# Ordering of the per-piece gate table between its tile-by-tile build and the expert-output accumulation on the Vector engine

A Trainium2 kernel in raw Bass, reviewed for correctness before it was run.

## The reference

~~~python
import numpy as np
import jax
import jax.numpy as jnp
def _softmax(x, axis=-1):
    return jax.nn.softmax(x, axis=axis)
def _gelu(x):
    return jax.nn.gelu(x, approximate=True)
def _silu(x):
    return jax.nn.silu(x)
def _sigmoid(x):
    return jax.nn.sigmoid(x)
def _layernorm(x, axis=-1, eps=1e-05):
    m = jnp.mean(x, axis=axis, keepdims=True)
    v = jnp.var(x, axis=axis, keepdims=True)
    return (x - m) / jnp.sqrt(v + eps)
def _scatter_add(tgt, idx, src, axis=0):
    return tgt.at[idx].add(src)
def _segment_sum(src, seg, n):
    return jax.ops.segment_sum(src, seg, n)
kernel_name = 'mk_perceiver_d1_seqx_r8_c4ef7a'
def setup_inputs(seed: int=0):
    np.random.seed(seed)
    _w = jnp.asarray
    def _rec_inputs():
        import jax
        import jax.numpy as jnp
        _rk = jax.random.key(seed)
        x = -0.0002928 + 1 * jax.random.normal(jax.random.fold_in(_rk, 1), (32, 64, 128), jnp.float32)
        _lenS = 64 - jax.random.randint(jax.random.fold_in(_rk, 7), (32,), 0, max(1, 64 // 4) + 1, jnp.int32)
        _lenS2 = 128 - jax.random.randint(jax.random.fold_in(_rk, 8), (32,), 0, max(1, 128 // 4) + 1, jnp.int32)
        _ctx_1024P = jax.random.normal(jax.random.fold_in(_rk, 11), (32, 16, 128), jnp.float32)
        _ctx_1024c = jax.random.dirichlet(jax.random.fold_in(_rk, 511), 0.3 * jnp.ones((16,), jnp.float32), (32, 128))
        _ctx_1024t = jnp.einsum('bsk,bkd->bsd', _ctx_1024c, _ctx_1024P)
        _ctx_1024t = _ctx_1024t * jax.lax.rsqrt(jnp.mean(jnp.square(_ctx_1024t)) + 1e-12) * 0.953939
        ctx_1024 = -1.39393e-06 + 0.999914 * (_ctx_1024t + 0.3 * jax.random.normal(jax.random.fold_in(_rk, 611), (32, 128, 128), jnp.float32))
        _validS = jnp.arange(64)[None, :] < _lenS[:, None]
        _validS2 = jnp.arange(128)[None, :] < _lenS2[:, None]
        _causal = jnp.tril(jnp.ones((64, 64), dtype=bool))
        mask_SxS2_ik0 = jnp.where(jnp.broadcast_to(_validS2[0:1, :], (64, 128)), 0, 1).astype(jnp.int32)
        return (x, ctx_1024, mask_SxS2_ik0)
    x, ctx_1024, mask_SxS2_ik0 = _rec_inputs()
    def _L0_xattn_setup():
        import jax, jax.numpy as jnp
        import numpy as np
        B, S, D, H = (2, 256, 128, 16)
        HD = D // H
        DENSITY = 0.1
        key = jax.random.key(seed)
        ks = jax.random.split(key, 12)
        scale = 0.02
        inp = {'query': jax.random.normal(ks[0], (B, S, D), jnp.float32), 'key': jax.random.normal(ks[1], (B, S, D), jnp.float32), 'value': jax.random.normal(ks[2], (B, S, D), jnp.float32)}
        m = jax.random.uniform(ks[3], (S, S)) < DENSITY
        m = m.at[jnp.arange(S), jnp.arange(S)].set(True)
        inp['mask'] = m.astype(jnp.int32)
        inp['Wq'] = jax.random.normal(ks[4], (D, D), jnp.float32) * scale
        inp['bq'] = jax.random.normal(ks[5], (D,), jnp.float32) * scale
        inp['Wk'] = jax.random.normal(ks[6], (D, D), jnp.float32) * scale
        inp['bk'] = jax.random.normal(ks[7], (D,), jnp.float32) * scale
        inp['Wv'] = jax.random.normal(ks[8], (D, D), jnp.float32) * scale
        inp['bv'] = jax.random.normal(ks[9], (D,), jnp.float32) * scale
        inp['Wo'] = jax.random.normal(ks[10], (D, D), jnp.float32) * scale
        inp['bo'] = jax.random.normal(ks[11], (D,), jnp.float32) * scale
        return inp
    _L0_xattn_all = _L0_xattn_setup()
    _L0_xattn_in = {k: v for k, v in _L0_xattn_all.items() if k in ('Wq', 'bq', 'Wk', 'bk', 'Wv', 'bv', 'Wo', 'bo')}
    del _L0_xattn_all
    def _L0_attn_setup():
        import jax, jax.numpy as jnp
        import numpy as np
        D_MODEL = 128
        D_HIDDEN = 32
        key = jax.random.key(seed)
        ks = jax.random.split(key, 10)
        B, T = (4, 512)
        s = lambda fan_in: 1.0 / np.sqrt(fan_in)
        return {'x': jax.random.normal(ks[0], (B, T, D_MODEL), dtype=jnp.float32), 'A': jnp.log(jnp.arange(1, D_HIDDEN + 1, dtype=jnp.float32)), 'Wb': jax.random.uniform(ks[1], (D_MODEL, D_HIDDEN), jnp.float32, -s(D_MODEL), s(D_MODEL)), 'bb': jax.random.uniform(ks[2], (D_HIDDEN,), jnp.float32, -s(D_MODEL), s(D_MODEL)), 'Wc': jax.random.uniform(ks[3], (D_HIDDEN, D_MODEL), jnp.float32, -s(D_HIDDEN), s(D_HIDDEN)), 'bc': jax.random.uniform(ks[4], (D_MODEL,), jnp.float32, -s(D_HIDDEN), s(D_HIDDEN)), 'Wd': jax.random.uniform(ks[5], (D_MODEL, D_MODEL), jnp.float32, -s(D_MODEL), s(D_MODEL)), 'bd': jax.random.uniform(ks[6], (D_MODEL,), jnp.float32, -s(D_MODEL), s(D_MODEL)), 'Wdelta': jax.random.uniform(ks[7], (D_MODEL, D_HIDDEN), jnp.float32, -s(D_MODEL), s(D_MODEL)), 'bdelta': jax.random.uniform(ks[8], (D_HIDDEN,), jnp.float32, -s(D_MODEL), s(D_MODEL))}
    _L0_attn_all = _L0_attn_setup()
    _L0_attn_in = {k: v for k, v in _L0_attn_all.items() if k in ('A', 'Wb', 'bb', 'Wc', 'bc', 'Wd', 'bd', 'Wdelta', 'bdelta')}
    del _L0_attn_all
    def _L0_ffn_setup():
        import jax, jax.numpy as jnp
        import numpy as np
        B, S, D, FF, E, L = (8, 256, 128, 512, 16, 4)
        def _unipool_layer(xt, router, W1, W2):
            logits = xt @ router
            probs = jax.nn.softmax(logits, axis=-1)
            w = jnp.max(probs, axis=-1)
            idx = jnp.argmax(probs, axis=-1)
            def body(acc, params):
                w1, w2, i = params
                h = jax.nn.silu(xt @ w1) @ w2
                sel = jnp.where(idx == i, w, 0.0)
                return (acc + sel[:, None] * h, None)
            out, _ = jax.lax.scan(body, jnp.zeros_like(xt), (W1, W2, jnp.arange(W1.shape[0])))
            return out
        key = jax.random.key(seed)
        k0, k1, k2, k3 = jax.random.split(key, 4)
        x = jax.random.normal(k0, (B, S, D), dtype=jnp.float32)
        routers = jax.random.normal(k1, (L, D, E), dtype=jnp.float32) * 0.02
        W1 = jax.random.normal(k2, (E, D, FF), dtype=jnp.float32) * 0.02
        W2 = jax.random.normal(k3, (E, FF, D), dtype=jnp.float32) * 0.02
        return {'x': x, 'routers': routers, 'W1': W1, 'W2': W2}
    _L0_ffn_all = _L0_ffn_setup()
    _L0_ffn_in = {k: v for k, v in _L0_ffn_all.items() if k in ('routers', 'W1', 'W2')}
    del _L0_ffn_all
    return {'x': x, 'ctx_1024': ctx_1024, 'mask_SxS2_ik0': mask_SxS2_ik0, 'L0_xattn_Wq': _L0_xattn_in['Wq'], 'L0_xattn_bq': _L0_xattn_in['bq'], 'L0_xattn_Wk': _L0_xattn_in['Wk'], 'L0_xattn_bk': _L0_xattn_in['bk'], 'L0_xattn_Wv': _L0_xattn_in['Wv'], 'L0_xattn_bv': _L0_xattn_in['bv'], 'L0_xattn_Wo': _L0_xattn_in['Wo'], 'L0_xattn_bo': _L0_xattn_in['bo'], 'L0_attn_A': _L0_attn_in['A'], 'L0_attn_Wb': _L0_attn_in['Wb'], 'L0_attn_bb': _L0_attn_in['bb'], 'L0_attn_Wc': _L0_attn_in['Wc'], 'L0_attn_bc': _L0_attn_in['bc'], 'L0_attn_Wd': _L0_attn_in['Wd'], 'L0_attn_bd': _L0_attn_in['bd'], 'L0_attn_Wdelta': _L0_attn_in['Wdelta'], 'L0_attn_bdelta': _L0_attn_in['bdelta'], 'L0_ffn_routers': _L0_ffn_in['routers'], 'L0_ffn_W1': _L0_ffn_in['W1'], 'L0_ffn_W2': _L0_ffn_in['W2']}
def reference(x, ctx_1024, mask_SxS2_ik0, L0_xattn_Wq, L0_xattn_bq, L0_xattn_Wk, L0_xattn_bk, L0_xattn_Wv, L0_xattn_bv, L0_xattn_Wo, L0_xattn_bo, L0_attn_A, L0_attn_Wb, L0_attn_bb, L0_attn_Wc, L0_attn_bc, L0_attn_Wd, L0_attn_bd, L0_attn_Wdelta, L0_attn_bdelta, L0_ffn_routers, L0_ffn_W1, L0_ffn_W2):
    import jax
    import jax.numpy as jnp
    def _L0_xattn_ref(query, key, value, mask, Wq, bq, Wk, bk, Wv, bv, Wo, bo):
        import jax, jax.numpy as jnp
        import numpy as np
        B, S, D, H = (2, 256, 128, 16)
        HD = D // H
        DENSITY = 0.1
        b = query.shape[0]
        q = (query @ Wq + bq).reshape(b, -1, H, HD).transpose(0, 2, 1, 3)
        k = (key @ Wk + bk).reshape(b, -1, H, HD).transpose(0, 2, 1, 3)
        v = (value @ Wv + bv).reshape(b, -1, H, HD).transpose(0, 2, 1, 3)
        keep = mask.astype(bool)
        scores = jnp.einsum('bhsd,bhtd->bhst', q, k) / jnp.sqrt(jnp.asarray(HD, q.dtype))
        neg = jnp.finfo(scores.dtype).min
        scores = jnp.where(keep[None, None], scores, neg)
        w = jax.nn.softmax(scores, axis=-1)
        w = jnp.where(keep[None, None], w, jnp.asarray(0, w.dtype))
        out = jnp.einsum('bhst,bhtd->bhsd', w, v)
        out = out.transpose(0, 2, 1, 3).reshape(b, -1, D)
        return out @ Wo + bo
    def _L0_attn_ref(x, A, Wb, bb, Wc, bc, Wd, bd, Wdelta, bdelta):
        import jax, jax.numpy as jnp
        import numpy as np
        D_MODEL = 128
        D_HIDDEN = 32
        delta = jax.nn.softplus(jnp.einsum('btc,ch->bth', x, Wdelta) + bdelta)
        A_log = -jax.nn.softplus(A)
        A_bar_log = delta * A_log
        B_bar = delta * (jnp.einsum('btc,ch->bth', x, Wb) + bb)
        A_log_cum = jnp.clip(jnp.cumsum(A_bar_log, axis=1), -20.0, 20.0)
        A_log_cum_shifted = jnp.concatenate([jnp.zeros_like(A_log_cum[:, :1, :]), A_log_cum[:, :-1, :]], axis=1)
        B_shift = B_bar * jnp.exp(-A_log_cum_shifted)
        h = jnp.exp(A_log_cum) * jnp.cumsum(B_shift, axis=1)
        out = jnp.einsum('bth,hc->btc', h, Wc) + bc + jnp.einsum('btc,cd->btd', x, Wd) + bd
        return out
    def _L0_ffn_ref(x, routers, W1, W2):
        import jax, jax.numpy as jnp
        import numpy as np
        B, S, D, FF, E, L = (8, 256, 128, 512, 16, 4)
        def _unipool_layer(xt, router, W1, W2):
            logits = xt @ router
            probs = jax.nn.softmax(logits, axis=-1)
            w = jnp.max(probs, axis=-1)
            idx = jnp.argmax(probs, axis=-1)
            def body(acc, params):
                w1, w2, i = params
                h = jax.nn.silu(xt @ w1) @ w2
                sel = jnp.where(idx == i, w, 0.0)
                return (acc + sel[:, None] * h, None)
            out, _ = jax.lax.scan(body, jnp.zeros_like(xt), (W1, W2, jnp.arange(W1.shape[0])))
            return out
        b, s, d = x.shape
        xt = x.reshape(-1, d)
        def step(carry, router):
            return (_unipool_layer(carry, router, W1, W2), None)
        xt, _ = jax.lax.scan(step, xt, routers)
        return xt.reshape(b, s, d)
    x = x + _L0_xattn_ref(_layernorm(x, axis=-1), ctx_1024, ctx_1024, mask_SxS2_ik0, L0_xattn_Wq, L0_xattn_bq, L0_xattn_Wk, L0_xattn_bk, L0_xattn_Wv, L0_xattn_bv, L0_xattn_Wo, L0_xattn_bo)
    x = x + _L0_attn_ref(_layernorm(x, axis=-1), L0_attn_A, L0_attn_Wb, L0_attn_bb, L0_attn_Wc, L0_attn_bc, L0_attn_Wd, L0_attn_bd, L0_attn_Wdelta, L0_attn_bdelta)
    x = x + _L0_ffn_ref(_layernorm(x, axis=-1), L0_ffn_routers, L0_ffn_W1, L0_ffn_W2)
    return x
_drawn_inputs = setup_inputs
def setup_inputs(seed=0):
    import zlib
    import numpy as np
    out = dict(_drawn_inputs(seed))
    spreads = {}
    factors = {}
    for name, (base, spread) in spreads.items():
        noise = np.random.default_rng([zlib.crc32(name.encode()), seed]).standard_normal(out[name].shape)
        drawn = base * np.exp(spread * noise) if base else spread * noise
        out[name] = jnp.asarray(drawn.astype(out[name].dtype))
    for name, factor in factors.items():
        out[name] = (out[name] * factor).astype(out[name].dtype)
    return out
~~~

## The kernel before

This version failed with a data race:

~~~text
RaceCondition: Single-core race (core 0)
READ(wpiece) without proper synchronization with prior op WRITE(wpiece) which is DVE instruction #340, but this READ is only synchronized with DVE instructions through #338.
Prior Instruction I-14709 : DVE TensorScalarPtr wait:S[pieces_weighed]>=1 out=[dt.float32@wpiece_set:[[32, 128], [1, 32]]] in=[dt.float32@curT_set+513:[[2048, 128], [16, 32]], dt.float32@xin_set+261:[[2112, 128], [1, 1]], dt.float32@wpiece_set:[[32, 128], [1, 32]]] op0=AluOpType.mult reverse0=False op1=AluOpType.add reverse1=False apply_transpose=False is_tensor_scalar_addr=False is_scalar_tensor_tensor=True is_tensor_tensor_scan=False negate_second_output=False  update:S[pieces_weighed]++1
Current Instruction I-14721 : DVE TensorScalarPtr out=[dt.float32@sums0_set:R[DVE_tmp_14719][[2368, 128], [1, 144]]] in=[dt.float32@bank6_set:[[512, 128], [1, 144]], dt.float32@wpiece_set:[[32, 128], [1, 1]], dt.float32@sums0_set:R[DVE_tmp_14719][[2368, 128], [1, 144]]] op0=AluOpType.mult reverse0=False op1=AluOpType.add reverse1=False apply_transpose=False is_tensor_scalar_addr=False is_scalar_tensor_tensor=True is_tensor_tensor_scan=False negate_second_output=False  update:S[y_ready]++1
~~~

Parts that the change does not touch are left out, as marked.

~~~python
from contextlib import ExitStack
import concourse.bass as bass
from concourse import mybir
P = 128
F32 = mybir.dt.float32
BF16 = mybir.dt.bfloat16
I32 = mybir.dt.int32
ACT = mybir.ActivationFunctionType
ALU = mybir.AluOpType
AX = mybir.AxisListType.X
EPS = 1e-5
MASKED = -1e30
HEADS = 16
def ds(start, size):
    return bass.ds(start, size)
def perceiver_block(nc, x, ctx, mask, Wq, bq, Wk, bk, Wv, bv, Wo, bo, A, Wb, bb, Wc, bc, Wd, bd,
                    Wdelta, bdelta, routers, W1, W2, out):
    B, S, D = x.shape
    T = ctx.shape[1]
    HD = D // HEADS
    H = A.shape[0]
    L, _, E = routers.shape
    FF = W1.shape[2]
    N = B * S
    NT = N // P
    BT = P // S
    NG = P // H
    GT = NT // NG
    GW = GT * P
    PIECES = NT + E - 1
    PC = 32
    FC = FF // P
    FIRST = 4
    ADDED = NT - 6
    PARTS = [(0, 4), (4, 7), (7, 10), (10, 13), (13, 16)]
    HALVES = [(0, 8), (8, 16)]
# ... lines 37 to 39 left out
    ROW = 132
    LG = E
    WW = LG + D
    OLD, GATE, ID = D, D + 1, D + 2
    region = nc.dram_tensor("expert_rows", (E * N, ROW), F32, kind="Internal").ap()
    token_rows = nc.dram_tensor("token_rows", (N, ROW), F32, kind="Internal").ap()
# ... lines 46 to 49 left out
    with ExitStack() as stack:
        def sb(name, shape, dt=F32):
            return stack.enter_context(nc.sbuf_tensor(name, shape, dt))
        def sem(name):
            return stack.enter_context(nc.semaphore(name))
        banks = [stack.enter_context(nc.psum_tensor(f"bank{i}", [P, 512], F32)) for i in range(8)]
# ... lines 56 to 140 left out
        names = """x_first_loaded x_loaded w_loaded later_loaded w1_loaded w2_loaded stored rows_stored
# ... lines 142 to 146 left out
            yrow_consts region_cleared y_zeroed ids_ready logits_done rmax_early rmax_ready ex_ready oh_ready rank_done
            place_ready source_ready pieces_ready pieces_weighed scattered x2_stored zeros_ready gates_ready rank_mm oht_ready inv_in carried_ready inv_done token_ready out_row out_scattered
            nmax_ready xo_ready rden_ready rstd_ready
            waited_alone w2T_mm w2T_evac slot_mm slot_evac slot_ready xT_mm xT_evac w1_staged h_mm tanh_done h_ready y_mm y_ready
            """.split()
        s = dict(zip(names, [sem(n) for n in names]))
# ... lines 153 to 166 left out
        W_ATT = 16 * len(attention_weights)
        W_LATER = 16 * len(later_weights)
# ... lines 169 to 185 left out
        def piece_steps(step):
            for i in range(PIECES + 2):
                step(i)
        def entry(table, piece, engine, most):
# ... lines 190 to 235 left out
        def _(pool):
# ... lines 237 to 364 left out
            def finish_rows():
# ... lines 366 to 370 left out
                for t in range(ADDED, NT):
                    pool.wait_ge(s["y_ready"], (L - 1) * PIECES + t)
                    g.indirect_dma_start(
                        out=yrows[0][:, t, 0:D], out_offset=None, in_=out_rows,
                        in_offset=bass.IndirectOffsetOnAxis(ap=token_i[:, t:t + 1], axis=0)) \
                        .then_inc(x2_gathered[t], 16)
                for t in range(ADDED):
                    pool.wait_ge(s["y_ready"], (L - 1) * PIECES + t + E)
                    g.indirect_dma_start(
                        out=out_rows, out_offset=bass.IndirectOffsetOnAxis(ap=token_i[:, t:t + 1], axis=0),
# ... lines 381 to 402 left out
        def _(act):
# ... lines 404 to 547 left out
            def one_layer(layer):
                routes = layer + 1 < L
                act.wait_ge(s["pieces_ready"], layer + 1)
                def step(i):
                    if i < PIECES:
                        e = entry(piece_expert, i, mybir.EngineType.Activation, E - 1)
                        if i >= 2:
                            act.wait_ge(s["h_mm"], layer * PIECES + (i - 1))
                        a.copy(w1_piece[:, i % 2, :], w1[:, ds(e * FF, FF)]).then_inc(s["w1_staged"], 1)
                    if i < NT:
                        act.wait_ge(s["xT_mm"], layer * NT + (i + 1))
                        a.copy(xT[:, i * P:(i + 1) * P], banks[i % 2][:, 0:P]).then_inc(s["xT_evac"], 1)
                    if 0 <= i - 1 < PIECES:
                        j = i - 1
                        act.wait_ge(s["h_mm"], layer * PIECES + (j + 1))
                        if j >= 2:
                            act.wait_ge(s["h_ready"], layer * PIECES + (j - 1))
                        a.activation(th[:, j % 2, :], banks[2 + j % 2][:, :], ACT.Tanh, scale=0.5) \
                            .then_inc(s["tanh_done"], 1)
# ... lines 567 to 580 left out
        def _(pe):
# ... lines 582 to 632 left out
            def transpose_probs(t, r):
# ... lines 634 to 638 left out
                elif r == 1:
                    if t + 3 < NT:
                        pe.wait_ge(s["a_evac"], t + 4)
                    else:
                        pe.wait_ge(s["v_evac"], min(t + 2, NT))
                elif r == 2:
                    pe.wait_ge(s["pt_evac_dve"], 2 * t + 1)
# ... lines 646 to 668 left out
            def project_out(t, u):
                pe.wait_ge(s["attn_ready"], t + 1)
                if t >= 1:
                    pe.wait_ge(s["x_updated"], t)
                pe.wait_ge(s["qk_evac"], min(t + 4, NT))
                mm(banks[7][:, 3 * P:4 * P], attnT[:, u, :], wo[:], start=True, stop=True) \
                    .then_inc(s["wo_done"], 1)
# ... lines 676 to 844 left out
            def one_layer(layer):
# ... lines 846 to 848 left out
                def count(j):
                    return layer * PIECES + j
                tile_of = [entry(piece_tile, 0, mybir.EngineType.PE, NT - 1)]
                def transpose_x(i):
# ... lines 853 to 858 left out
                def step(i):
                    if i != 1:
                        transpose_x(i)
                    if layer == 0 and i == 0:
                        fold(E - 3)
                    if 0 <= i - 1 < PIECES:
                        j = i - 1
                        if j < NT:
# ... lines 867 to 870 left out
                        for c in range(FC):
                            last = mm(banks[2 + j % 2][:, c * P:(c + 1) * P],
                                      w1_piece[:, j % 2, c * P:(c + 1) * P], xT[:, ds(tile_of[j] * P, P)],
                                      start=True, stop=True)
                            if c == 1 and i < PIECES:
                                tile_of.append(entry(piece_tile, i, mybir.EngineType.PE, NT - 1))
                        last.then_inc(s["h_mm"], 1)
# ... lines 878 to 881 left out
                    elif i in (1, 2):
                        stay_warm(banks[7], 3)
                    if 0 <= i - 2 < PIECES:
                        j = i - 2
                        e = entry(piece_expert, j, mybir.EngineType.PE, E - 1)
                        pe.wait_ge(s["h_ready"], count(j + 1))
                        if j >= 2:
                            pe.wait_ge(s["y_ready"], count(j - 1))
                        elif layer == 0 and j == 0:
                            pe.wait_ge(s["slot_evac"], E)
# ... lines 892 to 908 left out
        def _(dve):
# ... lines 910 to 928 left out
            def invert_std(n, tiles):
                dve.wait_ge(s["sqrt_ready"], n)
                v.reciprocal(rstd[:, tiles], rstd[:, tiles]).then_inc(s["rstd_ready"], 1)
                dve.wait_ge(s["rstd_ready"], n)
            def normalise_even_quarters(into):
                v.scalar_tensor_tensor(offset[:], mean[:], -1.0, rstd[:], ALU.mult, ALU.mult) \
                    .then_inc(s["offset_ready"], 1)
                for q in (0, 2):
                    for t in range(4 * q, 4 * q + 4):
                        last = normalise(into[:, t, 0:D], t)
                    last.then_inc(s["ln_even"], 1)
            def normalise(out, t):
                return v.tensor_scalar(out, xs[:, ds(t, 1), :].rearrange("p a d -> p (a d)"),
                                       mean[:, ds(t, 1)],
                                       rstd[:, ds(t, 1)], ALU.subtract, ALU.mult)
            dve.wait_ge(s["x_first_loaded"], 16)
            for t in range(FIRST):
                tile_stats(t)
            finish_stats(1, FIRST, slice(0, FIRST))
            def make_masks():
                dve.wait_ge(s["consts_pool"], 3)
                v.tensor_reduce(out=own_head[:], in_=head_of[:].rearrange("p (g j) -> p j g", j=4), axis=AX,
                                op=ALU.add).then_inc(s["consts_dve"], 1)
                dve.wait_ge(s["w_loaded"], W_ATT)
                for b in range(BT):
                    v.tensor_copy(bvr2[:, b * D:(b + 1) * D], bvr[:])
                v.tensor_scalar(mask_bias[:], mask_i[:], 0.0, MASKED, ALU.is_equal, ALU.mult)
                link(v.tensor_scalar(keep[:], mask_i[:], 0.0, None, ALU.not_equal))
                v.tensor_reduce(out=keep_any[:], in_=keep[:], axis=AX, op=ALU.max).then_inc(s["consts_dve"], 1)
            def values_evac(t, u):
                dve.wait_ge(s["v_done"], t + 1)
                if t >= 3:
                    dve.wait_ge(s["od_done"], t - 2)
                v.tensor_tensor(vm[:, t % 3, :, :].rearrange("p n (j x) -> p n j x", x=40)[:, :, :, 0:HD],
                                banks[5][:, 0:BT * D].rearrange("p (n j d) -> p n j d", j=4, d=HD),
                                bvr2[:].rearrange("p (n j d) -> p n j d", j=4, d=HD), ALU.add) \
                    .then_inc(s["v_evac"], 1)
            def scores_max(t, r, first):
                dve.wait_ge(scored[r], t + 1)
                if not first:
                    dve.wait_ge(s["exp_done"], 4 * (t - 1) + r + 1)
                v.tensor_reduce(out=nmax[:, r, :], in_=banks[r][:, :].rearrange("p (k t) -> p k t", k=4),
                                axis=AX, op=ALU.max, negate=True).then_inc(s["nmax_ready"], 1)
            def evac_inputs(t, u):
                dve.wait_ge(s["tr_done"], t + 1)
                if t >= 2:
                    dve.wait_ge(s["v_done"], t - 1)
                    dve.wait_ge(s["qk_done"], t - 1)
                v.tensor_copy(aT[:, u, :], banks[5][:, 0:3 * P]).then_inc(s["a_evac"], 1)
            def evac_pt(t, r):
                dve.wait_ge(s["pt_done"], 4 * t + r + 1)
                if t >= 1:
                    dve.wait_ge(s["od_done"], t)
                v.tensor_copy(ppT[:, r, :], banks[4 + r][:, :]).then_inc(s["pt_evac_dve"], 1)
            def attention_out(t, u):
                dve.wait_ge(s["od_done"], t + 1)
                if t >= 2:
                    dve.wait_ge(s["wo_done"], t - 1)
                v.reciprocal(rden[:], banks[6][:, P:2 * P]).then_inc(s["rden_ready"], 1)
                dve.wait_ge(s["rden_ready"], t + 1)
                v.tensor_tensor(attnT[:, u, :], banks[6][:, 0:P], rden[:], ALU.mult).then_inc(s["attn_ready"], 1)
            def residual(t, u):
                xt = xs[:, ds(t, 1), :].rearrange("p a d -> p (a d)")
                dve.wait_ge(s["xo_ready"], t + 1)
                dve.wait_ge(s["wo_done"], t + 1)
                v.scalar_tensor_tensor(xt, banks[7][:, 3 * P:4 * P], keep_any[:, 0:1], xt, ALU.mult, ALU.add) \
                    .then_inc(s["x_updated"], 1)
                dve.wait_ge(s["x_updated"], t + 1)
                tile_stats(t)
            def tile(t, u, first, last):
                if t >= 2:
                    attention_out(t - 2, u)
                scores_max(t, 0, first)
                scores_max(t, 1, first)
                if not last:
                    values_evac(t + 1, 1 - u)
                scores_max(t, 2, first)
                scores_max(t, 3, first)
                if t + 3 < NT:
                    evac_inputs(t + 3, 1 - u)
                if t >= 2:
                    residual(t - 2, u)
                evac_pt(t, 0)
                evac_pt(t, 1)
            invert_std(1, slice(0, FIRST))
            evac_inputs(0, 0)
            evac_inputs(1, 1)
            make_masks()
            values_evac(0, 0)
            evac_inputs(2, 0)
            dve.wait_ge(s["x_loaded"], 16)
            for t in range(FIRST, NT):
                tile_stats(t)
            finish_stats(2, NT, slice(FIRST, NT))
            invert_std(2, slice(FIRST, NT))
            each_tile(tile)
            attention_out(NT - 2, 0)
            residual(NT - 2, 0)
            attention_out(NT - 1, 1)
            residual(NT - 1, 1)
            dve.wait_ge(s["later_loaded"], W_LATER)
            dve.wait_ge(s["consts_late"], 2)
            link(v.tensor_tensor(bcr[:], bcr[:], bdr[:], ALU.add))
            finish_stats(3, 2 * NT, slice(0, NT))
            invert_std(3, slice(0, NT))
            normalise_even_quarters(cur)
            for q in (0, 2):
                dve.wait_ge(s["t_done"], q + 1)
                v.tensor_copy(curT[:, q * 512:(q + 1) * 512], banks[q][:, :]).then_inc(s["t_evac"], 1)
            dve.wait_ge(s["scan_abs"], 1)
            link(v.tensor_scalar(sA[:], banks[4][:, :], bdl4[:, 0:1], 0.0, ALU.add, ALU.max))
            link(v.tensor_scalar(a_tmp[:, 3:4], a4[:], 0.0, None, ALU.max))
            dve.wait_ge(s["scan_soft"], 1)
            link(v.tensor_tensor(a4[:], a_tmp[:, 2:3], a_tmp[:, 3:4], ALU.add))
            link(v.tensor_tensor(sA[:], sA[:], sC[:], ALU.add))
            link(v.tensor_scalar(sB[:], sA[:], a4[:, 0:1], -1.0, ALU.mult, ALU.mult))
            link(v.tensor_tensor_scan(sD[:], not_first[:], sB[:], 0.0, ALU.mult, ALU.add))
            v.tensor_scalar(sD[:], sD[:], -20.0, 20.0, ALU.max, ALU.min).then_inc(s["scan_cum"], 1)
            dve.wait_ge(s["scan_mm"], 2)
            v.scalar_tensor_tensor(sB[:], banks[5][:, :], bb4[:, 0:1], sA[:], ALU.add, ALU.mult) \
                .then_inc(s["scan_b"], 1)
            dve.wait_ge(s["scan_b"], 1)
            dve.wait_ge(s["scan_exp"], 1)
            link(v.tensor_tensor(sB[:].rearrange("p (b t) -> p b t", t=S),
                                 sB[:].rearrange("p (b t) -> p b t", t=S), decay[:, :, 0:S], ALU.mult))
            link(v.tensor_tensor_scan(sC[:], not_first[:], sB[:], 0.0, ALU.mult, ALU.add))
            dve.wait_ge(s["scan_exp"], 2)
            v.tensor_tensor(sC[:], sC[:], sA[:], ALU.mult).then_inc(s["scan_h"], 1)
            for q in range(4):
                dve.wait_ge(s["x2_ready"], q + 1)
                for t in range(4 * q, 4 * q + 4):
                    tile_stats(t)
            finish_stats(4, 3 * NT, slice(0, NT))
            invert_std(4, slice(0, NT))
            normalise_even_quarters(yrows[1])
            def by_expert(ap):
                return ap.rearrange("p (k e) -> p k e", e=E)
            def over_e(ap, n):
                return ap.unsqueeze(2).broadcast_to([P, n, E])
            def over_k(ap, n):
                return ap.unsqueeze(1).broadcast_to([P, n, E])
            def largest(r, b, early=0):
                a, z = parts(r)[b]
                if b == len(PARTS) - 1:
                    a, z = (a, z - 1) if early else (z - 1, z)
                if r == 0:
                    dve.wait_ge(s["logits_done"], z)
                    logits = by_expert(logits_bank[b][:, experts(a, z)])
                else:
                    dve.wait_ge(s["y_ready"], (r - 1) * PIECES + z - 1 + E)
                    logits = sums[(r + 1) % 2][:, a:z, 0:LG]
                last = v.tensor_reduce(out=nmx[:, a:z], in_=logits, axis=AX, op=ALU.max, negate=True)
                if r == 0:
                    link(last)
                    last = v.tensor_tensor(by_expert(ex[:, experts(a, z)]), logits, over_e(nmx[:, a:z], z - a), ALU.add)
                last.then_inc(s["rmax_early" if early else "rmax_ready"], 1)
            def choose(r, b):
                a, z = parts(r)[b]
                n, cols = z - a, experts(a, z)
                dve.wait_ge(s["ex_ready"], nth_part(r, b))
                link(v.tensor_reduce(out=mx[:, a:z], in_=by_expert(ex[:, cols]), axis=AX, op=ALU.max))
                link(v.tensor_tensor(by_expert(eq[:, cols]), by_expert(ex[:, cols]), over_e(mx[:, a:z], n),
                                     ALU.is_equal))
                link(v.tensor_tensor_scan(nth[:, cols], not_first16[:, cols], eq[:, cols], 0.0, ALU.mult, ALU.add))
                v.scalar_tensor_tensor(ohb[:, cols], nth[:, cols], 1.0, eq[:, cols], ALU.is_equal, ALU.mult) \
                    .then_inc(s["oh_ready"], 1)
            def weigh(r, b):
                a, z = parts(r)[b]
                link(v.tensor_reduce(out=sm[:, a:z], in_=by_expert(ex[:, experts(a, z)]), axis=AX, op=ALU.add))
                link(v.reciprocal(sm[:, a:z], sm[:, a:z]))
                v.scalar_tensor_tensor(yrows[(r + 1) % 2][:, a:z, GATE], mx[:, a:z], 0.5, sm[:, a:z],
                                       ALU.mult, ALU.mult)
            def weigh_at_once():
                link(v.tensor_reduce(out=sm[:], in_=by_expert(ex[:]), axis=AX, op=ALU.add))
                link(v.reciprocal(sm[:], sm[:]))
                dve.wait_ge(s["ids_ready"], 1)
                v.scalar_tensor_tensor(yrows[1][:, :, GATE], mx[:], 0.5, sm[:], ALU.mult, ALU.mult) \
                    .then_inc(s["gates_ready"], 1)
            def put(r, b):
                a, z = PARTS[b]
                dve.wait_ge(s["rank_done"], nth_placed(r, b))
                link(v.tensor_tensor(rk[:, experts(a, z)], rank_bank(b)[:, experts(a, z)], ohb[:, experts(a, z)],
                                     ALU.mult))
                link(v.tensor_reduce(out=place[:, a:z], in_=by_expert(rk[:, experts(a, z)]), axis=AX, op=ALU.add))
                v.tensor_copy(place_i[:, a:z], place[:, a:z]).then_inc(s["place_ready"], 1)
            def sources(a, z):
                n = z - a
                link(v.tensor_tensor(ends_cmp[:, a:z, :], over_e(sorted_pos[:, a:z], n), over_k(ends[:], n),
                                     ALU.is_ge))
                link(v.tensor_tensor(jump[:, a:z, :], ends_cmp[:, a:z, :], over_k(shift[:], n), ALU.mult))
                link(v.tensor_reduce(out=hop[:, a:z], in_=jump[:, a:z, :], axis=AX, op=ALU.add))
                v.tensor_tensor(source_i[:, a:z], hop[:, a:z], sorted_pos[:, a:z], ALU.add) \
                    .then_inc(s["source_ready"], 1)
            def weigh_pieces(layer, t):
                dve.wait_ge(gathered[t], (layer + 1) * 16)
                gate = xin[:, t, GATE:GATE + 1]
                if t == 0:
                    ins = v.tensor_scalar(wpiece[:], piece_hot[:, :, t], gate, None, ALU.mult)
                else:
                    dve.wait_ge(s["pieces_weighed"], layer * NT + t)
                    ins = v.scalar_tensor_tensor(wpiece[:], piece_hot[:, :, t], gate, wpiece[:], ALU.mult, ALU.add)
                ins.then_inc(s["pieces_weighed"], 1)
            def find_tokens():
                dve.wait_ge(s["rank_mm"], 1)
                link(v.tensor_tensor_scan(ends[:], ones[:, 0:E], banks[5][:, NT * E:(NT + 1) * E], 0.0,
                                          ALU.mult, ALU.add))
                link(v.tensor_tensor(starts[:], ends[:], banks[5][:, NT * E:(NT + 1) * E], ALU.subtract))
                link(v.tensor_tensor(by_expert(rk[:]), by_expert(banks[5][:, 0:NT * E]), over_k(starts[:], NT),
                                     ALU.add))
                link(v.tensor_tensor(rk[:], rk[:], ohb[:], ALU.mult))
                link(v.tensor_reduce(out=place[:], in_=by_expert(rk[:]), axis=AX, op=ALU.add))
                link(v.tensor_copy(place_i[:], place[:]))
                v.tensor_scalar(row_i[:], place_i[:], P - 1, None, ALU.bitwise_and)
                link(v.tensor_scalar(tile_i[:], place_i[:], P.bit_length() - 1, None, ALU.logical_shift_right))
                v.tensor_tensor(oht[:], iota_r[:, 0:NT].unsqueeze(1).broadcast_to([P, NT, NT]),
                                tile_i[:].unsqueeze(2).broadcast_to([P, NT, NT]), ALU.is_equal) \
                    .then_inc(s["oht_ready"], 1)
                for half in range(2):
                    a = slice(half * NT // 2, (half + 1) * NT // 2)
                    v.tensor_tensor(ohr[:, a, :], iota_r[:].unsqueeze(1).broadcast_to([P, NT // 2, P]),
                                    row_i[:, a].unsqueeze(2).broadcast_to([P, NT // 2, P]), ALU.is_equal) \
                        .then_inc(s["inv_in"], 1)
                link(v.tensor_tensor(ends_cmp, over_e(sorted_pos[:], NT), over_k(ends[:], NT), ALU.is_ge))
                dve.wait_ge(s["inv_done"], 1)
                inv = banks[4][:, 0:2 * NT].rearrange("p (v j) -> p v j", v=2)
                link(v.tensor_copy(token[:], inv[:, 0, :]))
                v.tensor_tensor(source_i[:], inv[:, 1, :], token[:], ALU.add).then_inc(s["source_ready"], 1)
            def begin_layer(layer):
                if layer == 0:
                    find_tokens()
                else:
                    link(v.tensor_tensor(counts[:], banks[2][:, NT * E:(NT + 1) * E], region_at[:], ALU.subtract))
                    v.tensor_scalar(shift[:], counts[:], -1.0, float(N), ALU.mult, ALU.add)
                    link(v.tensor_tensor_scan(ends[:], ones[:, 0:E], counts[:], 0.0, ALU.mult, ALU.add))
                    sources(0, 4)
                link(v.tensor_copy(end_i[:], ends[0:1, :]))
                link(v.tensor_scalar(end_i[:], end_i[:], P.bit_length() - 1, None, ALU.logical_shift_right))
                link(v.tensor_tensor(first_piece[:], end_i[:], iota_e1[:], ALU.add))
                link(v.tensor_tensor(pcmp[:], iota_j[0:1, :].unsqueeze(2).broadcast_to([1, PC, E - 1]),
                                     first_piece[:, 0:E - 1].unsqueeze(1).broadcast_to([1, PC, E - 1]),
                                     ALU.is_ge))
                link(v.tensor_reduce(out=pexp[:], in_=pcmp[:], axis=AX, op=ALU.add))
                v.tensor_copy(piece_expert[:], pexp[:])
                link(v.tensor_tensor(pexp_tile[:], iota_j[0:1, :], pexp[:], ALU.subtract))
                v.tensor_scalar(piece_tile[:], pexp_tile[:], float(NT - 1), None, ALU.min) \
                    .then_inc(s["pieces_ready"], 1)
                if layer > 0:
                    sources(4, NT)
                link(v.tensor_reduce(out=expert_at[:], in_=ends_cmp, axis=AX, op=ALU.add))
                link(v.tensor_tensor(piece_at[:], expert_at[:], iota_r[:, 0:NT], ALU.add))
                link(v.tensor_tensor(piece_hot, iota_j[:].unsqueeze(2).broadcast_to([P, PC, NT]),
                                     piece_at[:].unsqueeze(1).broadcast_to([P, PC, NT]), ALU.is_equal))
                dve.wait_ge(s["y_zeroed"], layer + 1)
            def one_layer(layer):
                routes = layer + 1 < L
                r = layer + 1
                begin_layer(layer)
                def count(j):
                    return layer * PIECES + j
                def finish(t):
                    dve.wait_ge(s["y_ready"], count(t + E))
                    dve.wait_ge(x2_gathered[t], 16)
                    v.tensor_tensor(yrows[0][:, t, 0:D], yrows[layer % 2][:, t, 0:D], yrows[0][:, t, 0:D], ALU.add) \
                        .then_inc(s["out_row"], 1)
                def step(i):
                    if 0 <= i - 1 < PIECES:
                        j = i - 1
                        dve.wait_ge(s["tanh_done"], count(j + 1))
                        if j >= 2:
                            dve.wait_ge(s["y_mm"], count(j - 1))
                        v.scalar_tensor_tensor(hh[:, j % 2, :], th[:, j % 2, :], 1.0, banks[2 + j % 2][:, :],
                                               ALU.add, ALU.mult).then_inc(s["h_ready"], 1)
                    if 0 <= i - 1 < NT:
                        weigh_pieces(layer, i - 1)
                    if routes and i == PIECES + 1:
                        put(r, 3)
                        largest(r, 4, early=1)
                    if 0 <= i - 2 < PIECES:
                        j = i - 2
                        tile_of = entry(piece_tile, j, mybir.EngineType.DVE, NT - 1)
                        dve.wait_ge(s["pieces_weighed"], layer * NT + min(j + 1, NT))
                        dve.wait_ge(s["y_mm"], count(j + 1))
                        if j >= 1:
                            dve.wait_ge(s["y_ready"], count(j))
                        first = 0 if routes else LG
                        sorted_tile = sums[layer % 2][:, ds(tile_of, 1), first:WW].rearrange("p a d -> p (a d)")
                        v.scalar_tensor_tensor(sorted_tile, banks[6 + j % 2][:, first:WW], wpiece[:, j:j + 1],
                                               sorted_tile, ALU.mult, ALU.add).then_inc(s["y_ready"], 1)
                    if routes:
                        for b in ending(i - 17):
                            largest(r, b)
                        for b in ending(i - 18):
                            choose(r, b)
                            weigh(r, b)
                        for b in ending(i - 20) if i <= PIECES else []:
                            put(r, b)
                    elif ADDED <= i - 17 < NT:
                        finish(i - 17)
                piece_steps(step)
                if routes:
                    choose(r, 4)
                    weigh(r, 4)
                    put(r, 4)
            for q in (1, 3):
                dve.wait_ge(s["t_done"], 4 + q + 1)
                v.tensor_copy(curT[:, q * 512:(q + 1) * 512], banks[q][:, :]).then_inc(rowsT_evac[q], 1)
            largest(0, 0)
            largest(0, 1)
            choose(0, 0)
            choose(0, 1)
            weigh_at_once()
            for layer in range(L):
                one_layer(layer)
_INS = ['x', 'ctx_1024', 'mask_SxS2_ik0', 'L0_xattn_Wq', 'L0_xattn_bq', 'L0_xattn_Wk', 'L0_xattn_bk',
        'L0_xattn_Wv', 'L0_xattn_bv', 'L0_xattn_Wo', 'L0_xattn_bo', 'L0_attn_A', 'L0_attn_Wb',
        'L0_attn_bb', 'L0_attn_Wc', 'L0_attn_bc', 'L0_attn_Wd', 'L0_attn_bd', 'L0_attn_Wdelta',
        'L0_attn_bdelta', 'L0_ffn_routers', 'L0_ffn_W1', 'L0_ffn_W2']
def kernel(**inputs):
    import numpy as _np
    import concourse.bacc as _bacc
    from concourse import mybir as _mybir
    from concourse.bass_utils import run_bass_kernel_spmd as _run
    nc = _bacc.Bacc("TRN2", target_bir_lowering=False, num_devices=1)
    arrays, args = {}, []
    for name in _INS:
        a = _np.ascontiguousarray(inputs[name])
        arrays[f"in_{name}_dram"] = a
        args.append(nc.dram_tensor(f"in_{name}_dram", a.shape, _mybir.dt.from_np(a.dtype), kind="ExternalInput").ap())
    shape = inputs["x"].shape
    args.append(nc.dram_tensor("out_0_dram", shape, _mybir.dt.from_np(_np.dtype("float32")), kind="ExternalOutput").ap())
    perceiver_block(nc, *args)
    r = _run(nc, [arrays], core_ids=[0])
    return r.results[0]["out_0_dram"]
~~~

## The change

The expert layers walk 31 (tile, expert) pieces over 16 sorted token tiles. The Vector engine builds `wpiece`, one gate column per piece, by adding each tile's contribution as soon as that tile's rows arrive, so accumulation can start before the whole table exists. The change makes each accumulation wait for the latest table update issued before it, and makes each table update wait for the accumulation that last read the table. Both waits use the existing counters `pieces_weighed` and `y_ready`.

~~~diff
--- before.py
+++ after.py
@@ -1125,8 +1125,10 @@
                 if t == 0:
                     ins = v.tensor_scalar(wpiece[:], piece_hot[:, :, t], gate, None, ALU.mult)
                 else:
                     dve.wait_ge(s["pieces_weighed"], layer * NT + t)
+                    if t >= 2:
+                        dve.wait_ge(s["y_ready"], layer * PIECES + t - 1)
                     ins = v.scalar_tensor_tensor(wpiece[:], piece_hot[:, :, t], gate, wpiece[:], ALU.mult, ALU.add)
                 ins.then_inc(s["pieces_weighed"], 1)
             def find_tokens():
                 dve.wait_ge(s["rank_mm"], 1)
@@ -1205,9 +1207,9 @@
                         largest(r, 4, early=1)
                     if 0 <= i - 2 < PIECES:
                         j = i - 2
                         tile_of = entry(piece_tile, j, mybir.EngineType.DVE, NT - 1)
-                        dve.wait_ge(s["pieces_weighed"], layer * NT + min(j + 1, NT))
+                        dve.wait_ge(s["pieces_weighed"], layer * NT + min(j + 2, NT))
                         dve.wait_ge(s["y_mm"], count(j + 1))
                         if j >= 1:
                             dve.wait_ge(s["y_ready"], count(j))
                         first = 0 if routes else LG
~~~

## The check

The check is the build for the chip, then a run in the instruction-level simulator with its race detector on. The run must end, and the outputs must be finite and agree with the reference within bounds. The ways it can end:

A. it passes
B. a data race: two accesses to the same memory (SBUF, PSUM or DRAM) that nothing orders, a PSUM bank conflict among them
C. a semaphore race: a wait that different increments can meet, or an increment or clear that is not ordered with a wait and can change what the wait sees
D. deadlock or hang: instructions wait on each other for ever, whether the build finds the cycle, the simulator stops, or the run times out
E. NaN or inf turns up in an output or on the way
F. wrong values: finite, but they differ from the reference by more than the check allows
G. a read of memory that was never written or still holds another tile's data, or an access out of bounds
H. the build refuses the kernel: no space, an operand or instruction that the hardware rules do not allow, or a check of the builder such as low-precision accumulation
I. the chip stops the program with an error

## The review, before the run

Sizes: `NT` = 16, `E` = 16, `PIECES` = 31, and `piece_steps` runs i = 0..32. In DVE order, step i issues the h product for j = i-1, then `weigh_pieces(layer, i-1)`, then the accumulation for j = i-2.

**wpiece, write then read.** Every weigh instruction rewrites all 32 columns, so a read of column j conflicts with any weigh still in flight. The Trainium skill's page "VectorE: DVE Perf Modes" says program order alone does not make a same-engine read-after-write safe. Before accumulation j, the newest weigh issued is t = j+1, which raises the counter to `layer*NT + j + 2`. The new wait `min(j + 2, NT)` asks for exactly that. For j = 0 (i = 2) it is 2, which covers the t = 1 write named in the race report. For j = 14 it is 16, and from j = 15 it stays 16 with no more weighs. The awaited weigh always precedes the wait in the queue, so the wait can be met.

**wpiece, read then write.** Weigh t runs at step t+1. The last accumulation before it is j = t-2 at step t, which leaves `y_ready` at `layer*PIECES + t - 1`. The added wait names that value. For t = 2 it is 1, which is accumulation 0. For t = 0 and 1 the layer has no earlier reader. The awaited accumulation is also earlier in the DVE queue and does not depend on weigh t, so no cycle arises.

**wpiece, layer boundary.** Weigh t = 0 has neither wait. Before it, `largest(r, 4)` waits for `y_ready` at `(r-1)*PIECES + 15 + 16`, all 31 accumulations of the previous layer. The linked instructions of `begin_layer` follow. Layer 3 has no successor. Layer 0's t = 0 writes the whole table, so nothing is read unwritten.

**wpiece, read-modify-write.** Weigh t waits for `pieces_weighed` at `layer*NT + t`, the preceding weigh. Each counter has one visible incrementing engine and its steps are chained, so no wait can be met by a wrong increment.

**Values.** Piece j has tile at most j, since `pexp_tile` is j minus the expert. Its column is complete after weigh j, and later weighs add zero there because `piece_at` = expert + t exceeds j. Waiting for one more weigh changes no number.

**piece_hot and xin.** `piece_hot` is written under `link`. It is overwritten next layer only after the j ≥ 14 accumulations waited for all 16 weighs. The gate read waits for `gathered[t]`. Refilling `xin` needs the next layer's sources, and `source_ready` is raised after all weighs in DVE order.

**sums.** Accumulation j waits for `y_ready` at `count(j)`. Columns 0:144 do not meet the gate column at 16+129 = 145. In `finish(t)`, `count(t + E)` is reached at the same step i = t+17.

**PSUM and h buffers.** Banks 6 and 7 are guarded by `y_ready` at `count(j - 1)` on PE. Across layers, `h_ready` for the new layer comes after the last accumulation in DVE order. Reuse of `hh` waits for `y_mm`.

**Early router maxima.** At i = 32, before accumulation 30, `largest(r, 4, early=1)` waits for 14+16 = 30, already issued at step 31. The later call waits for 31 after accumulation 30.

**Least trust.** The previous run stopped at layer 0, piece 0. The layer boundary (`begin_layer` for layer > 0, the zeroing of `sums`, the scatter and gather, and `finish_rows`) was not shown to run with this table scheme, and the Pool side is left out. The visible DVE orderings there hold. What remains is the risk of an unrelated race or wrong count in the unseen parts.

Chances: A 0.75, B 0.12, C 0.02, D 0.03, E 0.01, F 0.04, G 0.01, H 0.01, I 0.01.

Forecast: A

## The result

The version passed the check. It also gave the right result on a Trainium2 chip.

## Why

**The failing access, counted out.** In the failed run's report, the prior instruction waits for `pieces_weighed` of at least 1. It takes its gate from `xin_set+261`, which is 1*132 + 129, so it is `weigh_pieces(0, 1)`. The current instruction reads one column at the start of `wpiece` and writes 144 columns of `sums0_set`, so it is the accumulation for j = 0. Both are issued at step i = 2, the weigh first.

The old wait was `layer * NT + min(j + 1, NT)`, which is 1 there. It covered the t = 0 weigh, while the t = 1 weigh had already been issued and rewrites all 32 columns. The stored number would not have changed, because a later tile adds zero to an earlier piece's column, but nothing ordered the read after that write.

**Write before read, now.** The new wait asks for `layer * NT + min(j + 2, NT)`. At step i the newest weigh is t = i-1, and j = i-2, so the newest weigh is t = j+1 and leaves the counter at j+2 within the layer. The wait therefore names the last write in queue order for every j up to 14. From j = 14 on it stays at 16, and no weigh follows.

The earlier version with `j + 1` raced, and this one passes. That pair of runs shows that the earlier synchronisation was insufficient and that, for this check, the two waits together were enough.

Two nearby slips would have hung the engine (not run):
- `j + 3` would ask for a weigh that the DVE issues only in the next step, after the wait.
- Dropping `min` would ask for a seventeenth weigh at j = 15, which the layer does not have before that wait.

**Read before write, now.** Weigh t runs at step t+1, and the last accumulation before it is j = t-2, at step t. That accumulation raises `y_ready` to `layer * PIECES + t - 1`, the value in `dve.wait_ge(s["y_ready"], layer * PIECES + t - 1)`. Each accumulation with j of at least 1 also waits for `count(j)`, so earlier readers are covered too. Writing `t` in place of `t - 1` would name the accumulation issued after weigh t in the same step, and the DVE would wait for itself (not run).

**First writes of a layer.** Weighs t = 0 and t = 1 have no earlier reader in their own layer. For the previous layer, `largest(r, 4)` waits for `(r - 1) * PIECES + z - 1 + E`. With z = 16 that is all 31 accumulations, and it comes before `begin_layer`.

**Numbers.** The added waits change no operand. Piece j has tile j minus its expert, capped at 15, so its gate column is complete after weigh j (after the last weigh for j above 15), and the wait for `min(j + 2, NT)` asks for no less than that.

**What is not settled.** The two waits were added together, so no run shows what the `y_ready` wait does alone, or whether the detector would have reported that write after read. The failed run stopped at its first race, so it says nothing about later places. `link`, `parts`, `ending` and most of the Pool program are among the lines left out, and for them there are the passing results but no code to check.

## On a chip

This version gave the right result on a Trainium2 chip, but one right run does not show every relative timing of the engines and DMAs. For `wpiece` the ordering rests on the semaphore waits printed in the code, the two new ones among them; for the left-out Pool and DMA code nothing shown goes beyond the two passing results.

## The review in hindsight

The forecast of A was right. The step that decided it was "Before accumulation j, the newest weigh issued is t = j+1, which raises the counter to `layer*NT + j + 2`." It ties the wait to the last write issued, not to the last write that matters for column j, and the sentences after it check both ends of the range. The matching count for the reverse direction and the layer boundary closed the rest of `wpiece`.

There is a real gap. For `piece_hot` the review looks at the write under `link` and at the overwriting in the next layer. The race report prints its operand as `curT_set+513`, so it lies inside the allocation named for `curT`. The end of earlier uses of those bytes was not examined, and the pass, not the review, shows that this is in order.

## What to carry to other kernels

When an instruction rewrites a whole table and a later instruction on the same engine reads one column, make the wait name the last write issued before the read, even if that write adds only zeros to the column. The Trainium skill's page "VectorE: DVE Perf Modes" says that a Vector instruction can read stale data from the one before it without a semaphore. Check as well that the earlier writes are ordered before that one, and that the next write waits for the read. After raising such a wait by one, check at both ends of the loop that the awaited increment is issued earlier in the same queue, since a count that only a later instruction of that queue can reach makes the engine wait for itself.
